# A change to a kernel

A Trainium2 kernel in raw Bass. Each change is traced through the code before it is run; then its result is given, and at the end why.

## The inputs

The reference program's inputs, by name, type and shape:

~~~text
x: float32 [6250, 256]
src: int32 [100000]
dst: int32 [100000]
edge_attr_4: float32 [100000, 4]
edge_attr_8: float32 [100000, 8]
node_vec1: float32 [6250, 1]
L0_gnn_W_gc: float32 [256, 256]
L0_gnn_b_gc: float32 [256]
L0_gnn_W_res: float32 [256, 256]
L0_gnn_b_res: float32 [256]
L0_gnn_Wg: float32 [256, 64]
L0_gnn_bg: float32 [64]
L0_gnn_w1: float32 [64, 256, 512]
L0_gnn_b1: float32 [64, 512]
L0_gnn_w2: float32 [64, 512, 256]
L0_gnn_b2: float32 [64, 256]
L0_gnn_gamma: float32 [256]
L0_gnn_beta: float32 [256]
L1_gnn_w_neigh: float32 [256, 256]
L1_gnn_w_self: float32 [256, 256]
L1_gnn_b_self: float32 [256]
L2_gnn_W_conv: float32 [256, 128]
L2_gnn_b_conv: float32 [128]
L2_gnn_W_lin: float32 [128, 256]
L2_gnn_b_lin: float32 [256]
L3_gnn_sc_w0: float32 [64, 64]
L3_gnn_sc_w1: float32 [64, 64]
L3_gnn_lin1_w0: float32 [64, 64]
L3_gnn_lin1_w1: float32 [64, 64]
L3_gnn_fc_w1: float32 [8, 64]
L3_gnn_fc_w2: float32 [64, 256]
L3_gnn_lin2_w00: float32 [64, 64]
L3_gnn_lin2_w01: float32 [64, 64]
L3_gnn_lin2_w10: float32 [64, 64]
L3_gnn_lin2_w11: float32 [64, 64]
~~~

## The kernel

This version passes the check below. Parts that the changes do not touch are left out, as marked.

~~~python
from contextlib import ExitStack
import numpy as np
import concourse.bass as bass
from concourse import mybir
F32 = mybir.dt.float32
I32 = mybir.dt.int32
U32 = mybir.dt.uint32
BF16 = mybir.dt.bfloat16
ALU = mybir.AluOpType
ACT = mybir.ActivationFunctionType
AX_X = mybir.AxisListType.X
ds = bass.ds
N = 6250
E = 100000
D = 256
P = 125
T = N // P
Q = 128
WIN = 128
WPI = 16
WINDOWS = -(-((E + T * (WIN - 1)) // WIN) // WPI) * WPI
STEPS = WINDOWS // WPI
CHUNKS = -(-E // WIN)
PAIRS = WINDOWS
LOADS_C = 8
WC = -(-CHUNKS // LOADS_C)
# ... lines 27 to 35 left out
GROUPS_W = 8
WG = WINDOWS // GROUPS_W
EC = E // P
X_EXP = 64
HID = 512
CAP = 1024
MT = -(-((2 * N + X_EXP * (Q - 1)) // Q) // 6) * 6
TOK_ROWS = MT * Q
MUL = 64
# ... lines 45 to 50 left out
class Chain:
    def __init__(self, eng, sem, base=0):
        self.eng, self.sem, self.base, self.n = eng, sem, base, 0
# ... lines 54 to 57 left out
def for_tiles(eng, count, body, ahead=(), ring=2, turns=False):
    def call(f, t, b, turn):
        f(t, b, turn if turns else is_zero(turn))
    def step(t, b, turn, last_b):
        for lead, f in ahead:
            if last_b is None or last_b + lead < ring:
                call(f, t + lead, (b + lead) % ring, turn + (b + lead) // ring)
        call(body, t, b, turn)
# ... lines 66 to 92 left out
def dram(nc, name, shape, dt=F32):
    return nc.dram_tensor(name, shape, dt, kind="Internal").ap()
MOST = 112
SPREAD = (slice(0, MOST), slice(MOST, P))
def bc(ap, axis, shape):
    return ap.unsqueeze(axis).broadcast_to(shape)
class Net:
    def __init__(self, nc, ctx, a):
        self.nc, self.a = nc, a
        def sb(name, shape, dt=F32):
            return ctx.enter_context(nc.sbuf_tensor(name, shape, dt))
        self.x = sb("x_res", [P, T, D])
        self.acc_full = sb("acc", [Q, T * 2 * D])
        self.acc = self.acc_full[0:P, :]
        self.src_c = sb("src_c", [Q, WC * LOADS_C], I32)
        self.dst_p = sb("dst_p", [Q, PAIRS])
        self.tables = sb("tables", [Q, 2 * WINDOWS], I32)
        self.win_tab = self.tables[0:1, :]
        self.tile_of_pair = self.tables[TILE_ROW:TILE_ROW + 1, 0:PAIRS]
        self.landed_of_pair = self.tables[MSG_ROW:MSG_ROW + 1, 0:PAIRS]
        self.slot_of_pair = self.tables[MSG_ROW:MSG_ROW + 1, PAIRS:2 * PAIRS]
        self.gate_of_group = self.tables[GATE_ROW:GATE_ROW + 1, 0:GATES]
        self.first_edge_p = sb("first_edge_p", [WG, GROUPS_W], I32)
        self.base_col_p = sb("base_col_p", [WG, GROUPS_W])
        self.src_w = dram(nc, "src_w", [Q, WINDOWS], I32)
        self.dst_w = dram(nc, "dst_w", [Q, WINDOWS])
        self.ident = sb("ident", [Q, Q])
        self.iota_i = sb("iota_i", [Q, MT])
        self.first_edge = sb("first_edge", [WG, GROUPS_W], I32)
        self.base_col = sb("base_col", [WG, GROUPS_W])
        self.below = sb("below", [P, T])
        self.flag = sb("flag", [1, 1], I32)
        self.edges = dram(nc, "edges", [EPAD, 2], I32)
        self.attr = dram(nc, "attr", [EPAD, 4])
        self.scal_t = dram(nc, "scal_t", [8, EPAD])
        self.b2_parts = dram(nc, "b2_parts", [3, X_EXP, D], BF16)
        self.edge_rows = dram(nc, "edge_rows", [EPAD, ROW])
        self.ones = sb("ones", [Q, Q])
        self.tri = sb("tri", [Q, Q])
        self.deg_out = sb("deg_out", [P, T])
        self.deg_in = sb("deg_in", [P, T])
        self.ra = sb("ra", [P, T])
        self.rb = sb("rb", [P, T])
        self.root_out = sb("root_out", [P, T])
        self.root_in = sb("root_in", [P, T])
        self.root_loop = sb("root_loop", [P, T])
        self.mean_in = sb("mean_in", [P, T])
        self.rc = sb("rc", [P, T])
        self.rstd = sb("rstd", [P, T])
        self.nmr = sb("nmr", [P, T])
        self.eps = sb("eps", [Q, 1])
        self.bank = [ctx.enter_context(nc.psum_tensor(f"bank{i}", [Q, 512], F32)) for i in range(8)]
        self.used = []
# ... lines 146 to 149 left out
class Phase:
    def __init__(self, net, name):
        self.net, self.nc, self.name = net, net.nc, name
        self.ctx = ExitStack()
        if len(net.used) > 100:
            self.nc.clear_and_free_semaphores(net.used)
            self.nc.all_engine_barrier()
            net.used = []
# ... lines 158 to 161 left out
    def sb(self, name, shape, dt=F32):
        return self.ctx.enter_context(self.nc.sbuf_tensor(f"{self.name}_{name}", shape, dt))
    def sem(self, name):
        sem = self.nc.alloc_semaphore(f"{self.name}_{name}")
        self.net.used.append(sem)
        return sem
# ... lines 168 to 181 left out
def split_node(step, dve, ids, tile, lane, whole, size=P):
    step(dve.tensor_copy(lane, ids))
    step(dve.tensor_scalar(whole, lane, 1.0 / size, None, ALU.mult))
    step(dve.tensor_copy(tile, whole))
    step(dve.scalar_tensor_tensor(lane, tile, -float(size), lane, ALU.mult, ALU.add))
    low = whole.bitcast(F32)
    step(dve.tensor_scalar(low, lane, 0.0, None, ALU.is_lt))
    step(dve.tensor_tensor(tile, tile, low, ALU.subtract))
    step(dve.scalar_tensor_tensor(lane, low, float(size), lane, ALU.mult, ALU.add))
# ... lines 191 to 199 stand in the diff
        next_dst = base[:, 2 * EC:3 * EC].bitcast(I32)
        tiles, lanes = base[:, 3 * EC:4 * EC], base[:, 4 * EC:5 * EC]
        whole = base[:, 5 * EC:6 * EC].bitcast(I32)
        dst_f, next_f = base[:, 6 * EC:7 * EC], base[:, 7 * EC:8 * EC]
        junk = base[:, 8 * EC:9 * EC]
        SCRATCH, SIGNS = 16, 4
        BY_SIGN = 26
        scratch = [base[:, (9 + k) * EC:(10 + k) * EC] for k in range(SCRATCH)]
# ... lines 208 to 219 stand in the diff
        b2, s_b2, s_b2_split = ph.sb("b2", [X_EXP, D]), ph.sem("b2"), ph.sem("b2_split")
        b2_parts = [ph.sb(f"b2_part{k}", [X_EXP, D], BF16) for k in range(3)]
        below, count = net.below, ph.sb("count", [P, T])
        bad = ph.sb("bad", [P, 1])
        col = ph.sb("col", [T, 8])
        coli = ph.sb("coli", [T, 1], I32)
        spare_at = (9 + SCRATCH + SIGNS) * EC
        iota_w = net.acc_full[:, spare_at:spare_at + WINDOWS]
# ... lines 228 to 232 left out
        number = ph.sb("number", [WG, GROUPS_W])
        ends, twice, twice_i, tops, floors = (ph.sb("ends", [T, 2]), ph.sb("twice", [T, 2]), ph.sb("twice_i", [T, 2], I32),
                                              ph.sb("tops", [T, 2]), ph.sb("floors", [T, 2]))
        pairs_of, skips, some = ph.sb("pairs_of", [T, 1]), ph.sb("skips", [T, 1]), ph.sb("some", [T, 1])
        skips_bc = ph.sb("skips_bc", [T, Q])
        pair_number = ph.sb("pair_number", [WG, GROUPS_W])
        s_pair, s_pair_end, s_pair_past, s_pair_sum = ph.sem("pair"), ph.sem("pair_end"), ph.sem("pair_past"), ph.sem("pair_sum")
        line = slice(MSG_ROW, MSG_ROW + 1)
# ... lines 241 to 251 stand in the diff
            @block.gpsimd
            def _(pool):
                pool.memset(net.ones[:, :], 1.0).then_inc(s_const, 1)
                pool.memset(net.eps[:, :], LN_EPS).then_inc(s_const, 1)
                pool.memset(zero[:, :], 0.0).then_inc(s_zero, 1)
                pool.iota(iota_w[:, :], [[1, WINDOWS]], base=0, channel_multiplier=0,
                          allow_small_or_imprecise_dtypes=True).then_inc(s_const, 1)
                pool.iota(net.iota_i[:, :], [[1, MT]], base=0, channel_multiplier=0,
# ... lines 260 to 272 left out
            def _(sp):
                dst, tail = a["dst"], (P - 1) * EC
                for of in SPREAD:
                    sp.dma_start(ids[1][of, :], dst.rearrange("(p c) -> p c", c=EC)[of, :]).then_inc(s_ids[1], 16)
                for of in (slice(0, MOST), slice(MOST, P - 1)):
                    sp.dma_start(next_dst[of, :],
                                 dst[1:tail + 1].rearrange("(p c) -> p c", c=EC)[of, :]).then_inc(s_ids[1], 16)
                sp.dma_start(next_dst[P - 1:P, 0:EC - 1], dst[tail + 1:E].unsqueeze(0)).then_inc(s_ids[1], 16)
                sp.dma_start(next_dst[P - 1:P, EC - 1:EC], dst[E - 1:E].unsqueeze(0)).then_inc(s_ids[1], 16)
                for of in SPREAD:
                    sp.dma_start(ids[0][of, :], a["src"].rearrange("(p c) -> p c", c=EC)[of, :]).then_inc(s_ids[0], 16)
# ... lines 284 to 286 left out
                sp.wait_ge(s_zero, 2)
                for g in range(2 * T // CLEAR):
                    for of in SPREAD:
                        sp.dma_start(outb[CLEAR * P * g:CLEAR * P * (g + 1), :].rearrange("(p r) d -> p (r d)", p=P)[of, :],
                                     zero[of, :]).then_inc(s_clear, 16)
# ... lines 292 to 297 left out
            def _(act):
                act.wait_ge(s_ids[1], 96)
# ... lines 300 to 308 left out
                        act.wait_ge(s_sign, n - SIGNS + 1)
                    act.activation(sign_scratch[n % SIGNS], dst_f, ACT.Sign, bias=middles[:, b:b + 1], scale=-1.0,
                                   accum_out=signs[:, b:b + 1]).then_inc(s_sign, 1)
                act.wait_ge(s_copies, 48)
# ... lines 313 to 321 stand in the diff
                dve.wait_ge(s_ids[1], 96)
                dve.tensor_copy(next_f, next_dst)
                dve.tensor_copy(dst_f, ids[1]).then_inc(s_float, 1)
                dve.wait_ge(s_float, 2)
# ... lines 326 to 339 left out
                step(dve.tensor_copy(col[:, 0:1], small[0:T, 0:1]))
                ceil_div(step, dve, col[:, 1:2], col[:, 0:1], WIN, coli[:, :], col[:, 2:3])
                dve.scalar_tensor_tensor(col[:, 3:4], col[:, 1:2], -float(WIN), col[:, 0:1],
                                         ALU.mult, ALU.add).then_inc(s_pairs, 1)
# ... lines 344 to 349 stand in the diff
                    dve.tensor_scalar(net.win_tab[0:1, of], tile_h[k][0:1, 0:HALF], float(T - 1), None, ALU.min)
                    dve.scalar_tensor_tensor(edge_row[:, of],
                                             iota_w[0:1, of], float(WIN), first_h[k][0:1, 0:HALF],
                                             ALU.mult, ALU.add).then_inc(s_edge, 1)
                dve.wait_ge(s_edge, 2)
                dve.tensor_scalar(net.win_tab[0:1, WINDOWS:2 * WINDOWS], edge_row[:, :], float(E), None, ALU.min)
                step(dve.tensor_tensor(first_col[:, :], number[:, :], by_window[0:WG, 0:GROUPS_W], ALU.add))
# ... lines 357 to 378 left out
                dve.wait_ge(s_pair_sum, 5 + 2 * GROUPS_W)
                dve.tensor_copy(net.gate_of_group, net.bank[7][GATE_ROW:GATE_ROW + 1, 0:GATES])
                for k in (0, 1):
# ... lines 382 to 384 left out
                    dve.tensor_tensor(chunk_row[:, of], iota_w[line, of], first_h[k][line, 0:HALF], ALU.add).then_inc(s_pair, 1)
# ... lines 386 to 389 left out
                step(dve.tensor_copy(over_row.bitcast(I32), scaled_row))
                step(dve.tensor_copy(scaled_row, over_row.bitcast(I32)))
                step(dve.scalar_tensor_tensor(chunk_row, scaled_row, -float(RING_C), chunk_row, ALU.mult, ALU.add))
                step(dve.tensor_scalar(over_row, chunk_row, 0.0, float(RING_C), ALU.is_lt, ALU.mult))
                dve.tensor_tensor(net.slot_of_pair, chunk_row, over_row, ALU.add)
                step(dve.tensor_tensor(pair_number[:, :], pair_number[:, :], by_window[0:WG, 2 * GROUPS_W:3 * GROUPS_W], ALU.add))
# ... lines 396 to 419 stand in the diff
                pe.wait_ge(s_below, BY_SIGN + 3)
                pe.matmul(small[0:T, 0:1], count[:, :], net.ones[0:P, 0:1], start=True, stop=True).then_inc(s_cnt, 1)
                pe.matmul(small[0:1, 2:3], bad[:, :], net.ones[0:P, 0:1], start=True, stop=True).then_inc(s_cnt, 1)
# ... lines 423 to 426 left out
                for k in (0, 1):
                    of = past[:, k * HALF:(k + 1) * HALF]
                    pe.matmul(tile_h[k][0:1, 0:HALF], net.ones[0:T, 0:1], of, start=True, stop=True).then_inc(s_sum, 1)
                    pe.matmul(first_h[k][0:1, 0:HALF], col[:, 3:4], of, start=True, stop=True).then_inc(s_sum, 1)
                for g in range(GROUPS_W):
                    of = past[:, WG * g:WG * (g + 1)]
                    pe.matmul(by_window[0:WG, g:g + 1], of, col[:, 3:4], start=True, stop=True).then_inc(s_sum, 1)
# ... lines 434 to 437 left out
                pe.matmul(net.bank[7][:, 0:GATES], net.ones[0:T, 0:Q], gate_in[:, :], start=True, stop=True).then_inc(s_pair_sum, 1)
                pe.wait_ge(s_pair_past, 1)
                for k in (0, 1):
                    of = past[:, k * HALF:(k + 1) * HALF]
                    pe.matmul(tile_h[k][:, 0:HALF], net.ones[0:T, 0:Q], of, start=True, stop=True).then_inc(s_pair_sum, 1)
                    pe.matmul(first_h[k][:, 0:HALF], skips_bc[:, :], of, start=True, stop=True).then_inc(s_pair_sum, 1)
                for g in range(GROUPS_W):
                    of, at = past[:, WG * g:WG * (g + 1)], 2 * GROUPS_W + g
# ... lines 446 to 465 stand in the diff
    dst = base[:, EC:2 * EC].bitcast(I32)
    tiles, lanes = base[:, 2 * EC:3 * EC], base[:, 3 * EC:4 * EC]
    whole, place = base[:, 4 * EC:5 * EC].bitcast(I32), base[:, 5 * EC:6 * EC]
    scal_rows = dram(nc, "scal_rows", [E, 8])
    of_column = "(p c) k -> p c k"
    sources = (a["edge_index"][0:E].rearrange(of_column, c=EC), a["edge_attr"][0:E].rearrange(of_column, c=EC),
               a["edge_attr_8"].rearrange(of_column, c=EC))
    targets = (net.edges, net.attr, scal_rows)
    with net.phase("group") as ph:
        count, offset, junk = ph.sb("count", [P, T]), ph.sb("offset", [P, T]), ph.sb("junk", [P, T])
        to = [ph.sb(f"to{b}", [P, 1], I32) for b in (0, 1)]
        rec = [(ph.sb(f"ids{b}", [P, 2], I32), ph.sb(f"attr{b}", [P, 4]), ph.sb(f"scal{b}", [P, 8])) for b in (0, 1)]
        rows = [ph.sb(f"rows{b}", [P, 8]) for b in (0, 1)]
        cols = [ph.sb(f"cols{b}", [8, P]) for b in (0, 1)]
        s_step, s_count, s_offset, s_place = ph.sem("step"), ph.sem("count"), ph.sem("offset"), ph.sem("place")
        s_rec, s_to, s_sent = [ph.sem("rec0"), ph.sem("rec1")], ph.sem("to"), [ph.sem("sent0"), ph.sem("sent1")]
        s_idle, s_grouped, s_rows = ph.sem("idle"), ph.sem("grouped"), [ph.sem("rows0"), ph.sem("rows1")]
        s_turned, s_flat, s_stored = ph.sem("turned"), ph.sem("flat"), [ph.sem("stored0"), ph.sem("stored1")]
        def unordered(eng):
            return eng.If(eng.value_load(net.flag[0:1, 0:1], min_val=0, max_val=E) > 0)
        with ph.block() as block:
            @block.vector
            def _(dve):
                with unordered(dve):
# ... lines 490 to 495 left out
                    dve.tensor_copy(offset[:, :], net.bank[0][0:P, 0:T]).then_inc(s_place, 1)
                    with dve.Fori(0, EC) as c:
                        dve.wait_ge(s_place, 2 * c + 1)
                        dve.scalar_tensor_tensor(junk[:, :], net.iota_i[0:P, 0:T], tiles[:, ds(c, 1)], offset[:, :],
                                                 ALU.is_equal, ALU.mult,
                                                 accum_out=place[:, ds(c, 1)]).then_inc(s_place, 1)
                        dve.wait_ge(s_place, 2 * c + 2)
                        dve.scalar_tensor_tensor(offset[:, :], net.iota_i[0:P, 0:T], tiles[:, ds(c, 1)], offset[:, :],
                                                 ALU.is_equal, ALU.add).then_inc(s_place, 1)
                    dve.wait_ge(s_place, 2 * EC + 1)
                    def stage(t, b, first):
                        if not first:
                            dve.wait_ge(s_sent[b], (t - b) * 24)
                        dve.tensor_copy(to[b][:, :], place[:, ds(t, 1)]).then_inc(s_to, 1)
                    for_tiles(dve, EC, stage)
                    def copy(t, b, first):
# ... lines 512 to 514 left out
                        dve.tensor_copy(cols[b][:, :], net.bank[b][0:8, 0:P]).then_inc(s_flat, 1)
                    for_tiles(dve, EC, copy)
            @block.tensor
            def _(pe):
                with unordered(pe):
                    pe.wait_ge(s_count, 1)
                    pe.matmul(net.bank[0][0:P, 0:T], net.tri[0:P, 0:P], count[:, :], start=True, stop=False,
                              skip_group_check=True)
                    pe.matmul(net.bank[0][0:P, 1:T], net.ones[0:P, 0:P], net.below[:, 0:T - 1], start=False, stop=True,
                              skip_group_check=True).then_inc(s_offset, 1)
                    def turn(t, b, first):
                        pe.wait_ge(s_rows[b], (t - b) * 8 + 16)
                        if not first:
                            pe.wait_ge(s_flat, t - 1)
                        pe.transpose(net.bank[b][0:8, 0:P], rows[b][:, :], net.ident[0:P, 0:P]).then_inc(s_turned, 1)
                    for_tiles(pe, EC, turn)
            @block.sync
            def _(sp):
                with unordered(sp):
                    def load(t, b, first):
                        if not first:
                            sp.wait_ge(s_sent[b], (t - b) * 24)
                        for r, of in zip(rec[b], sources):
                            sp.dma_start(r[:, :], of[:, ds(t, 1), :].rearrange("p c k -> p (c k)")).then_inc(s_rec[b], 16)
                    for_tiles(sp, EC, load)
                    def load_rows(t, b, first):
                        if not first:
                            sp.wait_ge(s_turned, t - 1)
                        sp.dma_start(rows[b][:, :], scal_rows[ds(P * t, P), :]).then_inc(s_rows[b], 16)
# ... lines 544 to 546 left out
            def _(pool):
                with unordered(pool):
# ... lines 549 to 557 left out
                    for b in (0, 1):
                        pool.wait_ge(s_sent[b], 24 * EC)
                    pool.sem_inc(s_grouped, 1)
            @block.scalar
            def _(act):
                with unordered(act):
                    def store(t, b, first):
                        act.wait_ge(s_flat, t + 1)
                        act.dma_start(net.scal_t[:, ds(P * t, P)], cols[b][:, :]).then_inc(s_stored[b], 16)
# ... lines 567 to 576 stand in the diff
        dst_w = [ph.sb(f"dst_w{g}", [WG, WIN]) for g in range(GROUPS_W)]
        dst_p = [ph.sb(f"dst_p{g}", [WG, WIN]) for g in range(GROUPS_W)]
        all_src = net.acc_full[:, 0:WINDOWS].bitcast(I32)
# ... lines 580 to 586 stand in the diff
            def _(pool):
                for g in range(GROUPS_W):
                    pool.indirect_dma_start(
                        out=got_p[g][:, :], out_offset=None, in_=net.edges[:, :],
                        in_offset=bass.IndirectOffsetOnAxis(ap=net.first_edge_p[:, g:g + 1], axis=0)).then_inc(s_got_p, 16)
                for g in range(GROUPS_W):
                    pool.indirect_dma_start(
                        out=got_w[g][:, :], out_offset=None, in_=net.edges[:, :],
                        in_offset=bass.IndirectOffsetOnAxis(ap=net.first_edge[:, g:g + 1], axis=0)).then_inc(s_got_w, 16)
            @block.sync
            def _(sp):
                sp.dma_start(got_c[:, :, :], net.edges[0:WC * LOADS_C * WIN, :].rearrange(
                    "(g l e) k -> l g (e k)", g=LOADS_C, l=WC)).then_inc(s_chunk, 16)
                sp.wait_ge(s_all, 2)
                sp.dma_start(net.src_w[:, :], all_src[:, :]).then_inc(s_kept, 16)
                sp.wait_ge(s_all, 4)
                sp.dma_start(net.dst_w[:, :], all_dst[:, :]).then_inc(s_kept, 16)
# ... lines 604 to 645 stand in the diff
HOT_W = 126
BLOCK = 4
def tiles_of(table, first):
    return table[ds(P * first, P * STORE), :].rearrange("(t p) d -> p t d", p=P)
def aggregate(net, tag, table, degrees=False, root=None, shift=None, batches=(0, 0), kept_hots=None):
    sums = D + 1 if degrees else D
    acc = net.acc_view(D)
    HOTS, HOT_AHEAD = 8, 6
    KEPT = 4
    BANKS = 4
    with net.phase(tag) as ph:
        msg = ph.sb("msg", [Q, RING_C, sums])
        hot = [ph.sb(f"hot{r}", [Q, HOT_W]) for r in range(HOTS)]
        if kept_hots is not None:
            free, size = net.acc_full[:, T * D:2 * T * D], BLOCK * HOT_W
            window_hots = [free[:, r * size:(r + 1) * size].rearrange("p (b n) -> p b n", n=HOT_W) for r in range(KEPT)]
            dst_w = free[:, KEPT * size:KEPT * size + WINDOWS]
# ... lines 663 to 665 left out
        s_hot, s_sum, s_add = ph.sem("hot"), ph.sem("sum"), ph.sem("add")
# ... lines 667 to 676 left out
        first_batch, count = batches
# ... lines 678 to 692 left out
        with ph.block() as block:
# ... lines 694 to 713 left out
            def _(dve):
# ... lines 715 to 722 left out
                def add(i, w, tile):
                    dve.wait_ge(s_sum, WPI * i + w + 1)
                    dve.wait_ge(s_add, WPI * i + w + BANKS)
                    row, bank = node_row(acc, tile), net.bank[w % BANKS]
# ... lines 727 to 730 left out
                def body(i, tile, last):
                    tiles = load_values(dve, net.tile_of_pair[:, WPI * i:WPI * (i + 1)], T - 1)
# ... lines 733 to 813 left out
            def _(act):
# ... lines 815 to 819 left out
                def keep(j, c):
                    n = BATCH * j + c
                    to, of = (m.rearrange("p (k h n) -> p k h n", k=2, h=2)
# ... lines 823 to 899 left out
def table_stage(net, tag, table, load, stage, products, scale, make_w=None, by=None, keep=True, clear=None,
                clear_sums=False, init=False, after=None, normed=False):
    RING = 2 * STORE
    with net.phase(tag) as ph:
# ... lines 904 to 907 left out
        turned, product, made, beside = net.bank[0:2], net.bank[2:4], net.bank[4], net.bank[5:7]
# ... lines 909 to 913 left out
        s_stored, s_clear, s_zero = [ph.sem("stored0"), ph.sem("stored1")], ph.sem("clear"), ph.sem("zero")
# ... lines 915 to 917 left out
        def cols(t):
# ... lines 919 to 985 left out
                def turn(t):
                    pe.wait_ge(s_staged, t + 1)
                    if t >= 2:
                        pe.wait_ge(s_copied, t - 1)
                    for c in (0, 1):
                        mm = pe.transpose(turned[t % 2][:, c * P:(c + 1) * P], rows[t % STORE][:, c * Q:(c + 1) * Q],
                                          net.ident[0:P, 0:P])
                    mm.then_inc(s_turned, 1)
# ... lines 994 to 1049 left out
def last_stage(net, sums, parts, out):
    RING = 3
    with net.phase("last") as ph:
        cols = [ph.sb(f"cols{b}", [Q, 4 * P]) for b in range(RING)]
        rows = [ph.sb(f"rows{b}", [P, STORE, D]) for b in (0, 1)]
        w = ph.sb("w", [Q, 2, MUL])
        turned, product = net.bank[0:RING], net.bank[RING:2 * RING]
# ... lines 1057 to 1078 left out
                def turn(t):
                    if t >= RING:
                        pe.wait_ge(s_copied, t - RING + 1)
                    of = node_row(sums, t)
                    for c in range(4):
                        mm = pe.transpose(turned[t % RING][:, c * P:(c + 1) * P], of[:, c * Q:(c + 1) * Q],
                                          net.ident[0:P, 0:P])
                    mm.then_inc(s_turned, 1)
# ... lines 1087 to 1116 left out
        for name, _, pairs in items:
# ... lines 1118 to 1123 left out
def row_of(vector, parts=P):
# ... lines 1125 to 1127 left out
def hold_clock(pe, net, count, width=512):
# ... lines 1129 to 1131 left out
def route(net, tokens, xm, logits, top, top_i, pick, twos, state):
    a = net.a
    RING = 4
    RANKED = 5
    with net.phase("route") as ph:
        cols = [ph.sb(f"cols{b}", [Q, 2 * P]) for b in range(RING)]
        wg, bg = ph.sb("wg", [Q, 2, X_EXP]), ph.sb("bg", [P, X_EXP])
        turned, product = net.bank[0:3], net.bank[3:6]
        s_w, s_clip, s_root, s_recip = ph.sem("w"), ph.sem("clip"), ph.sem("root"), ph.sem("recip")
        s_even, s_odd, s_scaled, s_kept = ph.sem("even"), ph.sem("odd"), ph.sem("scaled"), ph.sem("kept")
        s_turned, s_copied, s_product = ph.sem("turned"), ph.sem("copied"), ph.sem("product")
# ... lines 1143 to 1191 left out
                def turn(t):
                    sem, count = made(t)
                    pe.wait_ge(sem, count)
                    if t >= 3:
                        pe.wait_ge(s_copied, t - 2)
                    for c in (0, 1):
                        mm = pe.transpose(turned[t % 3][:, c * P:(c + 1) * P], node_row(xm, t)[:, c * Q:(c + 1) * Q],
                                          net.ident[0:P, 0:P])
                    mm.then_inc(s_turned, 1)
# ... lines 1201 to 1255 left out
def experts(net, tokens, outb):
    nc, a = net.nc, net.a
    xm = net.acc_view(D)
    with ExitStack() as ctx:
        def sb(name, shape, dt=F32):
            return ctx.enter_context(nc.sbuf_tensor(f"moe_{name}", shape, dt))
        mask = sb("mask", [P, T, X_EXP])
        top = sb("top", [P, T, 8])
# ... lines 1264 to 1272 left out
        pick = choosing.enter_context(nc.sbuf_tensor("moe_pick", [P, T, X_EXP, 2], BF16))
# ... lines 1274 to 1276 left out
        with net.phase("rank") as ph:
# ... lines 1278 to 1282 left out
            tiles, ends, start, zero = (ph.sb(name, [P, X_EXP]) for name in ("tiles", "ends", "start", "zero"))
# ... lines 1284 to 1290 left out
            GROUP, RING = 4, 3
# ... lines 1292 to 1308 left out
                ph.sem(name) for name in ("step", "diff", "exp", "ends", "end_col", "end", "past", "rows"))
            by_row, by_turn, small, exp_h = net.bank[4], net.bank[5], net.bank[2], net.bank[3]
            with ph.block() as block:
# ... lines 1312 to 1352 left out
                def _(dve):
# ... lines 1354 to 1404 left out
                    row_of, turn = by_row[:, 0:MT], by_turn[:, 0:MT]
# ... lines 1406 to 1418 left out
        with net.phase("ffn") as ph:
            R = RING = 6
            KD, KH = D // Q, HID // Q
# ... lines 1422 to 1430 left out
            cols = [ph.sb(f"cols{r}", [Q, KD, Q]) for r in (0, 1)]
            hid = [ph.sb(f"hid{r}", [Q, KH, Q]) for r in (0, 1)]
            res = [ph.sb(f"res{r}", [Q, D]) for r in (0, 1)]
            turned, hidden, product = net.bank[0:2], net.bank[2:4], net.bank[4:6]
            s_w = [ph.sem(f"w{r}") for r in range(R)]
            s_in = [ph.sem(f"in{r}") for r in range(R)]
            s_turned, s_copied, s_hidden, s_gelu = ph.sem("turned"), ph.sem("copied"), ph.sem("hidden"), ph.sem("gelu")
            s_product, s_res, s_stored = ph.sem("product"), ph.sem("res"), [ph.sem("st0"), ph.sem("st1")]
            s_idle = ph.sem("idle")
            with ph.block() as block:
# ... lines 1441 to 1479 left out
                def _(pe):
                    def turn(t, b, turn):
                        loaded(pe, s_in, b, turn)
                        if not (is_zero(turn) and b < 2):
                            pe.wait_ge(s_copied, t - 1)
                        for c in range(KD):
                            mm = pe.transpose(turned[b % 2][:, c * Q:(c + 1) * Q], rows[b % R][:, c * Q:(c + 1) * Q],
                                              net.ident[:, :])
                        mm.then_inc(s_turned, 1)
                    def up(t, b, turn):
# ... lines 1490 to 1493 left out
                        for j in range(KH):
                            for c in range(KD):
                                mm = pe.matmul(hidden[b % 2][:, j * Q:(j + 1) * Q], w1[b % R][:, c, j * Q:(j + 1) * Q],
# ... lines 1497 to 1539 left out
        with net.phase("take") as ph:
# ... lines 1541 to 1548 left out
            s_sums, s_var, s_root, s_step = ph.sem("sums"), ph.sem("var"), ph.sem("root"), ph.sem("step")
            first, sums, squares = net.bank[0], net.bank[1], net.bank[2]
# ... lines 1551 to 1612 left out
def tensor_product_edges(net, table, kept_hots, src_w):
    acc = net.acc_view(2 * D)
    R, RW, RM, RB = 12, 6, 3, 4
    with net.phase("tp") as ph:
# ... lines 1617 to 1619 left out
        hot = [ph.sb(f"hot{r}", [Q, BLOCK, HOT_W]) for r in range(RB)]
# ... lines 1621 to 1624 left out
        s_hot = [ph.sem(f"hot{r}") for r in range(RB)]
        s_hots, s_msg, s_sum, s_add = ph.sem("hots"), ph.sem("msg"), ph.sem("sum"), ph.sem("add")
        banks = net.bank
        with ph.block() as block:
# ... lines 1629 to 1659 left out
            def _(act):
                for w in range(WINDOWS):
                    if w % BLOCK == 0:
                        act.wait_ge(s_hot[w // BLOCK % RB], 16 * (w // BLOCK // RB) + 16)
# ... lines 1664 to 1671 left out
            def _(pe):
                for w in range(WINDOWS):
                    if w >= len(banks):
                        pe.wait_ge(s_add, w - len(banks) + 1)
                    if w % BLOCK == 0:
                        pe.wait_ge(s_hot[w // BLOCK % RB], 16 * (w // BLOCK // RB) + 16)
                    pe.wait_ge(s_msg, w + 1)
                    m, out = msg[w % RM], banks[w % len(banks)][0:P, :].rearrange("p (b n) -> p b n", n=MUL)
                    pe.matmul(out[:, 0:8:2, :], hot[w // BLOCK % RB][:, w % BLOCK, 0:P], m[:, 0:4, :], start=True, stop=False,
                              skip_group_check=True)
                    pe.wait_ge(s_hots, w + 1)
                    for c in range(3):
                        mm = pe.matmul(out[:, 1:4 + 2 * c:2 + 2 * c, :], hots[w % RM][:, c, :], m[:, 4 + c:8:3 - c, :],
                                       start=False, stop=(c == 2), skip_group_check=True)
                    mm.then_inc(s_sum, 1)
            @block.vector
            def _(dve):
                def stage(w):
                    if w % WPI == 0:
                        dve.tensor_copy(idx[w // WPI % 2][:, :].bitcast(F32),
                                        src_w[:, w:w + WPI].bitcast(F32)).then_inc(s_idx, 1)
                def multiply(w):
# ... lines 1694 to 1702 left out
                    dve.tensor_tensor(quad, bc(wv[:, 2:4, :], 2, [Q, 2, 3, MUL]),
                                      bc(sv[:, 1:4, :], 1, [Q, 2, 3, MUL]), ALU.mult).then_inc(s_msg, 1)
                tiles = {}
                def add(w):
# ... lines 1707 to 1712 left out
                    row = node_row(acc, tiles[w % WPI])
                    dve.tensor_tensor(row, row, banks[w % len(banks)][0:P, :], ALU.add).then_inc(s_add, 1)
                staggered(WINDOWS, (18, stage), (2, multiply), (0, add))
def gnn_kernel(nc, a, out):
    with ExitStack() as ctx:
        net = Net(nc, ctx, a)
        table0, table1 = dram(nc, "table0", [N, D]), dram(nc, "table1", [N, D])
# ... lines 1720 to 1728 stand in the diff
            return act.activation(rows[:, :], node_row(net.x, t), ACT.Relu, bias=net.nmr[:, ds(t, 1)],
                                  scale=net.rstd[:, ds(t, 1)])
        def two_products(pe, cols, po, beside):
            for c in (0, 1):
                mm = pe.matmul(po[0:P, 0:D], cols[:, c * P:(c + 1) * P], net.got["w"][:, c, :], start=(c == 0), stop=(c == 1))
            return mm
# ... lines 1735 to 1746 left out
        def conv_then_lin(pe, made):
            for c in (0, 1):
                mm = pe.matmul(made[:, c * D:(c + 1) * D], net.got["conv_t"][:, c * Q:(c + 1) * Q], net.got["lin"][:, :],
# ... lines 1750 to 1758 left out
        src_w = ctx.enter_context(nc.sbuf_tensor("all_src_w", [Q, WINDOWS], I32))
        load_node_attr(net, src_w)
        parts = "p (u c) -> p c u"
# ... lines 1762 to 1767 left out
        def products3(pe, cols, po, beside):
            w = net.got["w"]
            for c in (0, 1):
                of = cols[:, c * P:(c + 1) * P]
                pe.matmul(po[0:P, c * Q:(c + 1) * Q], of, w[:, c, :], start=(c == 0), stop=True, skip_group_check=True)
                mm = pe.matmul(beside[0:P, c * Q:(c + 1) * Q], of, w[:, 2 + c, :], start=(c == 0), stop=True,
                               skip_group_check=True)
# ... lines 1775 to 1787 left out
def root_of_degree(net, tag, degree, wanted):
    with net.phase(tag) as ph:
        s_clip, s_root, s_step = ph.sem("clip"), ph.sem("root"), ph.sem("step")
# ... lines 1791 to 1848 left out
    for k, (top, low) in enumerate((("lin1_w0", "lin1_w1"), ("lin1_w1", "lin1_w1"), ("sc_w0", "sc_w1"), ("sc_w1", "sc_w1"))):
# ... lines 1850 to 1863 left out
~~~

## The check

Each version is built for the chip and then run in the instruction-level simulator with its race detector on. The run must end, and the outputs must be finite and agree with the reference within bounds. A version can fail by a data race, a semaphore race, a deadlock, NaN or inf, wrong values, a read of memory that it has not written, or a refusal by the build. The simulator fills memory that was never written with NaN and refuses most reads of bytes that still belong to an earlier tile.

## Change 1, to the kernel above

~~~diff
--- before.py
+++ after.py
@@ -191,9 +191,17 @@
     step(dve.tensor_scalar(low, lane, float(size), None, ALU.is_ge))
     step(dve.tensor_tensor(tile, tile, low, ALU.add))
     step(dve.scalar_tensor_tensor(lane, low, -float(size), lane, ALU.mult, ALU.add))
-def prepare(net, outb):
+COLS = 8
+class Sources:
+    def __init__(self, nc, ctx):
+        def sb(name, shape, dt=BF16):
+            return ctx.enter_context(nc.sbuf_tensor(f"sources_{name}", shape, dt))
+        self.tiles, self.lanes, self.numbers = sb("tiles", [P, EC]), sb("lanes", [P, EC]), sb("numbers", [P, P, 2])
+        self.lane_hot = [sb(f"lane_hot{k}", [P, COLS // 2, P, 2]) for k in (0, 1)]
+        self.tile_hot = [sb(f"tile_hot{k}", [P, COLS // 2, T, 2]) for k in (0, 1)]
+        self.zero, self.by_tile = sb("zero", [P, P]), sb("by_tile", [T, P], F32)
+def prepare(net, outb, sources):
     a = net.a
-    COLS = 8
     with net.phase("prep") as ph:
         base = net.acc
         ids = [base[:, k * EC:(k + 1) * EC].bitcast(I32) for k in (0, 1)]
@@ -208,12 +216,6 @@
         sign_scratch = [base[:, (9 + SCRATCH + k) * EC:(10 + SCRATCH + k) * EC] for k in range(SIGNS)]
         middles, signs, s_sign = ph.sb("middles", [P, T]), ph.sb("signs", [P, T]), ph.sem("sign")
         s_float = ph.sem("float")
-        tiles_bf, lanes_bf = ph.sb("tiles_bf", [P, EC], BF16), ph.sb("lanes_bf", [P, EC], BF16)
-        iota_bf = ph.sb("iota_bf", [P, P, 2], BF16)
-        lane_hot = [ph.sb(f"lane_hot{k}", [P, COLS // 2, P, 2], BF16) for k in (0, 1)]
-        tile_hot = [ph.sb(f"tile_hot{k}", [P, COLS // 2, T, 2], BF16) for k in (0, 1)]
-        zero_bf = ph.sb("zero_bf", [P, P], BF16)
-        by_tile, s_by_tile = ph.sb("by_tile", [T, P]), ph.sem("by_tile")
         CLEAR = 20
         zero, s_clear = ph.sb("zero", [P, CLEAR * D]), ph.sem("clear")
         bounds = ph.sb("bounds", [P, T])
@@ -241,11 +243,11 @@
         chunk_row = net.acc_full[line, 9 * EC:9 * EC + PAIRS]
         scaled_row, over_row = (net.acc_full[line, 9 * EC + k * PAIRS:9 * EC + (k + 1) * PAIRS] for k in (1, 2))
         s_const, s_x, s_ids = ph.sem("const"), ph.sem("x"), [ph.sem("src"), ph.sem("dst")]
-        s_step, s_hot, s_used, s_hist = ph.sem("step"), ph.sem("hot"), ph.sem("used"), ph.sem("hist")
+        s_step = ph.sem("step")
         s_below, s_cnt, s_pairs, s_end = ph.sem("below"), ph.sem("cnt"), ph.sem("pairs"), ph.sem("end")
         s_edge = ph.sem("edge")
         s_past, s_sum, s_copies, s_zero = ph.sem("past"), ph.sem("sum"), ph.sem("copies"), ph.sem("zero")
-        hist, tile_h, first_h = net.bank[0], net.bank[1:3], net.bank[3:5]
+        tile_h, first_h = net.bank[1:3], net.bank[3:5]
         small, by_window = net.bank[5], net.bank[6]
         HALF = WINDOWS // 2
         with ph.block() as block:
@@ -313,9 +315,9 @@
             @block.vector
             def _(dve):
                 step = Chain(dve, s_step)
-                dve.memset(zero_bf[:, :], 0.0).then_inc(s_zero, 1)
+                dve.memset(sources.zero[:, :], 0.0).then_inc(s_zero, 1)
                 dve.wait_ge(s_const, 9)
-                dve.tensor_copy(iota_bf[:, :, :], bc(net.iota_i[0:P, 0:P], 2, [P, P, 2]))
+                dve.tensor_copy(sources.numbers[:, :, :], bc(net.iota_i[0:P, 0:P], 2, [P, P, 2]))
                 dve.tensor_scalar(middles[:, :], net.iota_i[0:P, 0:T], float(P), float(P) - 0.5, ALU.mult,
                                   ALU.add).then_inc(s_float, 1)
                 step(dve.tensor_scalar(bounds[:, :], net.iota_i[0:P, 0:T], float(P), float(P), ALU.mult, ALU.add))
@@ -344,6 +346,10 @@
                 dve.wait_ge(s_end, 1)
                 step(dve.tensor_tensor(col[:, 4:5], small[0:T, 1:2], col[:, 1:2], ALU.add))
                 dve.tensor_scalar(past[:, :], iota_w[0:T, :], col[:, 4:5], None, ALU.is_ge).then_inc(s_past, 1)
+                dve.wait_ge(s_ids[0], 32)
+                split_node(step, dve, ids[0], tiles, lanes, whole)
+                dve.tensor_copy(sources.tiles[:, :], tiles)
+                dve.tensor_copy(sources.lanes[:, :], lanes)
                 dve.wait_ge(s_sum, 4 + 2 * GROUPS_W)
                 for k in (0, 1):
                     of = slice(k * HALF, (k + 1) * HALF)
@@ -396,24 +402,6 @@
                 step(dve.tensor_scalar(pair_number[:, :], pair_number[:, :], float(CHUNKS), float(WIN), ALU.min, ALU.mult))
                 dve.tensor_copy(net.first_edge_p[:, :], pair_number[:, :])
                 dve.tensor_scalar(net.base_col_p[:, :], by_window[0:WG, 3 * GROUPS_W:4 * GROUPS_W], float(P), None, ALU.mult)
-                dve.wait_ge(s_ids[0], 32)
-                split_node(step, dve, ids[0], tiles, lanes, whole)
-                dve.tensor_copy(tiles_bf[:, :], tiles)
-                step(dve.tensor_copy(lanes_bf[:, :], lanes))
-                def one_hots(hot, of, cols, size):
-                    pairs = of[:, cols].rearrange("p (c two) -> p c two", two=2)
-                    return dve.tensor_tensor(hot[:, :, :, :], bc(pairs, 2, [P, COLS // 2, size, 2]),
-                                             bc(iota_bf[:, 0:size, :], 1, [P, COLS // 2, size, 2]), ALU.is_equal)
-                with dve.Fori(0, EC // COLS // 2) as g:
-                    for k in (0, 1):
-                        dve.wait_ge(s_used, 2 * g + 1 + k)
-                        cols = ds(COLS * (2 * g + k), COLS)
-                        one_hots(lane_hot[k], lanes_bf, cols, P).then_inc(s_hot, 1)
-                        one_hots(tile_hot[k], tiles_bf, cols, T).then_inc(s_hot, 1)
-                dve.wait_ge(s_hist, 1)
-                dve.tensor_copy(by_tile[:, :], hist[0:T, 0:P]).then_inc(s_by_tile, 1)
-                dve.wait_ge(s_hist, 2)
-                dve.tensor_scalar(net.deg_out[:, :], hist[0:P, P:P + T], 1.0, None, ALU.max)
             @block.tensor
             def _(pe):
                 pe.wait_ge(s_const, 9)
@@ -446,20 +434,6 @@
                     pe.matmul(by_window[0:WG, at:at + 1], of, skips[:, :], start=True, stop=True).then_inc(s_pair_sum, 1)
                     pe.matmul(by_window[0:WG, GROUPS_W + at:GROUPS_W + at + 1], of, net.ones[0:T, 0:1],
                               start=True, stop=True).then_inc(s_pair_sum, 1)
-                pe.wait_ge(s_zero, 2)
-                pe.matmul(hist[0:T, 0:P], zero_bf[:, 0:T], zero_bf[:, :], start=True, stop=False,
-                          skip_group_check=True).then_inc(s_used, 2)
-                with pe.Fori(0, EC // COLS // 2) as g:
-                    for k in (0, 1):
-                        pe.wait_ge(s_hot, 4 * g + 2 + 2 * k)
-                        for j in range(COLS):
-                            mm = pe.matmul(hist[0:T, 0:P], tile_hot[k][:, j // 2, :, j % 2], lane_hot[k][:, j // 2, :, j % 2],
-                                           start=False, stop=False, skip_group_check=True)
-                        mm.then_inc(s_used, 1)
-                pe.matmul(hist[0:T, 0:P], zero_bf[:, 0:T], zero_bf[:, :], start=False, stop=True,
-                          skip_group_check=True).then_inc(s_hist, 1)
-                pe.wait_ge(s_by_tile, 1)
-                pe.transpose(hist[0:P, P:P + T], by_tile[:, :], net.ident[0:T, 0:T]).then_inc(s_hist, 1)
 def group_edges(net):
     nc, a = net.nc, net.a
     base = net.acc
@@ -567,10 +541,10 @@
                     for_tiles(act, EC, store)
                     for b in (0, 1):
                         act.wait_ge(s_stored[b], 8 * EC)
-def load_windows(net):
+def load_windows(net, sources):
     with net.phase("windows") as ph:
-        got_p = [ph.sb(f"got_p{g}", [WG, 2 * WIN], I32) for g in range(GROUPS_W)]
-        got_w = [ph.sb(f"got_w{g}", [WG, 2 * WIN], I32) for g in range(GROUPS_W)]
+        got_p, got_w = ([net.acc_full[0:WG, 2 * WINDOWS + (k * GROUPS_W + g) * 2 * WIN:2 * WINDOWS + (k * GROUPS_W + g + 1) * 2 * WIN]
+                         .bitcast(I32) for g in range(GROUPS_W)] for k in (0, 1))
         got_c = ph.sb("got_c", [WC, LOADS_C, 2 * WIN], I32)
         src_c = [ph.sb(f"src_c{g}", [WC, WIN]) for g in range(LOADS_C)]
         src_w = [ph.sb(f"src_w{g}", [WG, WIN]) for g in range(GROUPS_W)]
@@ -580,7 +554,12 @@
         all_dst = net.acc_full[:, WINDOWS:2 * WINDOWS]
         s_chunk, s_got_p, s_got_w, s_flat, s_turned = ph.sem("chunk"), ph.sem("got_p"), ph.sem("got_w"), ph.sem("flat"), ph.sem("turned")
         s_all, s_kept = ph.sem("all"), ph.sem("kept")
-        to_src_c, to_dst_p, to_src_w, to_dst_w = (net.bank[2 * k:2 * k + 2] for k in range(4))
+        to_src_c, to_dst_p, to_src_w = (net.bank[2 * k:2 * k + 2] for k in range(3))
+        to_dst_w, hist, turned = to_src_c, net.bank[6], net.bank[7]
+        s_hot, s_used, s_hist, s_by_tile, s_read = (ph.sem("hot"), ph.sem("used"), ph.sem("hist"), ph.sem("by_tile"),
+                                                    ph.sem("read"))
+        GROUPS = EC // COLS
+        FIRST = (9, 15, 18, 24, 28, 30)
         HALF, HALF_C = WINDOWS // 2, WC * LOADS_C // 2
         with ph.block() as block:
             @block.gpsimd
@@ -604,42 +583,82 @@
                 sp.wait_ge(s_kept, 32)
             @block.vector
             def _(dve):
+                def one_hots(hot, of, g, size):
+                    pairs = of[:, COLS * g:COLS * (g + 1)].rearrange("p (c two) -> p c two", two=2)
+                    return dve.tensor_tensor(hot[:, :, :, :], bc(pairs, 2, [P, COLS // 2, size, 2]),
+                                             bc(sources.numbers[:, 0:size, :], 1, [P, COLS // 2, size, 2]), ALU.is_equal)
+                def count(first, end):
+                    for g in range(first, end):
+                        dve.wait_ge(s_used, g + 1)
+                        one_hots(sources.lane_hot[g % 2], sources.lanes, g, P).then_inc(s_hot, 1)
+                        one_hots(sources.tile_hot[g % 2], sources.tiles, g, T).then_inc(s_hot, 1)
+                count(0, FIRST[0])
                 dve.wait_ge(s_chunk, 16)
                 for g in range(LOADS_C):
                     dve.tensor_copy(src_c[g][:, :], got_c[:, g, 0::2]).then_inc(s_flat, 1)
+                count(FIRST[0], FIRST[1])
                 dve.wait_ge(s_got_p, 16 * GROUPS_W)
                 for g in range(GROUPS_W):
                     dve.tensor_scalar(dst_p[g][:, :], got_p[g][:, 1::2], net.base_col_p[:, g:g + 1], None,
                                       ALU.subtract).then_inc(s_flat, 1)
                 dve.wait_ge(s_turned, LOADS_C)
                 for k in (0, 1):
-                    dve.tensor_copy(net.src_c[:, k * HALF_C:(k + 1) * HALF_C], to_src_c[k][:, 0:HALF_C])
+                    dve.tensor_copy(net.src_c[:, k * HALF_C:(k + 1) * HALF_C], to_src_c[k][:, 0:HALF_C]).then_inc(s_read, 1)
+                count(FIRST[1], FIRST[2])
                 dve.wait_ge(s_turned, LOADS_C + GROUPS_W)
                 for k in (0, 1):
                     dve.tensor_copy(net.dst_p[:, k * HALF:(k + 1) * HALF], to_dst_p[k][:, 0:HALF])
+                count(FIRST[2], FIRST[3])
                 dve.wait_ge(s_got_w, 16 * GROUPS_W)
                 for g in range(GROUPS_W):
                     dve.tensor_copy(src_w[g][:, :], got_w[g][:, 0::2]).then_inc(s_flat, 1)
                 for g in range(GROUPS_W):
                     dve.tensor_scalar(dst_w[g][:, :], got_w[g][:, 1::2], net.base_col[:, g:g + 1], None,
                                       ALU.subtract).then_inc(s_flat, 1)
+                count(FIRST[3], FIRST[4])
                 dve.wait_ge(s_turned, LOADS_C + 2 * GROUPS_W)
                 for k in (0, 1):
                     dve.tensor_copy(all_src[:, k * HALF:(k + 1) * HALF], to_src_w[k][:, 0:HALF]).then_inc(s_all, 1)
+                count(FIRST[4], FIRST[5])
                 dve.wait_ge(s_turned, LOADS_C + 3 * GROUPS_W)
                 for k in (0, 1):
                     dve.tensor_copy(all_dst[:, k * HALF:(k + 1) * HALF], to_dst_w[k][:, 0:HALF]).then_inc(s_all, 1)
+                count(FIRST[5], GROUPS)
+                dve.wait_ge(s_hist, 1)
+                dve.tensor_copy(sources.by_tile[:, :], hist[0:T, 0:P]).then_inc(s_by_tile, 1)
+                dve.wait_ge(s_hist, 2)
+                dve.tensor_scalar(net.deg_out[:, :], turned[0:P, 0:T], 1.0, None, ALU.max)
             @block.tensor
             def _(pe):
-                n = 0
-                for of, to, width, parts in ((src_c, to_src_c, WC, LOADS_C), (dst_p, to_dst_p, WG, GROUPS_W),
-                                             (src_w, to_src_w, WG, GROUPS_W), (dst_w, to_dst_w, WG, GROUPS_W)):
+                def count(first, end):
+                    for g in range(first, end):
+                        pe.wait_ge(s_hot, 2 * g + 2)
+                        for j in range(COLS):
+                            mm = pe.matmul(hist[0:T, 0:P], sources.tile_hot[g % 2][:, j // 2, :, j % 2],
+                                           sources.lane_hot[g % 2][:, j // 2, :, j % 2], start=False, stop=False,
+                                           skip_group_check=True)
+                        mm.then_inc(s_used, 1)
+                def turn(of, to, width, parts, before):
                     for g in range(parts):
-                        n += 1
-                        pe.wait_ge(s_flat, n)
+                        pe.wait_ge(s_flat, before + g + 1)
                         k, c = divmod(g, parts // 2)
                         pe.transpose(to[k][:, width * c:width * (c + 1)], of[g][:, :],
                                      net.ident[0:width, 0:width]).then_inc(s_turned, 1)
+                pe.matmul(hist[0:T, 0:P], sources.zero[:, 0:T], sources.zero[:, :], start=True, stop=False,
+                          skip_group_check=True).then_inc(s_used, 2)
+                count(0, FIRST[0])
+                turn(src_c, to_src_c, WC, LOADS_C, 0)
+                count(FIRST[0], FIRST[1])
+                turn(dst_p, to_dst_p, WG, GROUPS_W, LOADS_C)
+                count(FIRST[1], FIRST[3])
+                turn(src_w, to_src_w, WG, GROUPS_W, LOADS_C + GROUPS_W)
+                pe.wait_ge(s_read, 2)
+                turn(dst_w, to_dst_w, WG, GROUPS_W, LOADS_C + 2 * GROUPS_W)
+                count(FIRST[3], GROUPS)
+                pe.matmul(hist[0:T, 0:P], sources.zero[:, 0:T], sources.zero[:, :], start=False, stop=True,
+                          skip_group_check=True).then_inc(s_hist, 1)
+                pe.wait_ge(s_by_tile, 1)
+                pe.transpose(turned[0:P, 0:T], sources.by_tile[:, :], net.ident[0:T, 0:T]).then_inc(s_hist, 1)
 def node_row(view, t):
     return view[:, ds(t, 1), :].rearrange("p a d -> p (a d)")
 STORE = 5
@@ -1720,9 +1739,11 @@
         table2, table3 = dram(nc, "table2", [N, D]), dram(nc, "table3", [N, D])
         tokens, outb = dram(nc, "tokens", [N, D]), dram(nc, "expert_rows", [2 * N + TOK_ROWS, D])
         kept_hots = dram(nc, "kept_hots", [WINDOWS // BLOCK, Q, BLOCK * HOT_W])
-        prepare(net, outb)
-        group_edges(net)
-        load_windows(net)
+        with ExitStack() as counting:
+            sources = Sources(nc, counting)
+            prepare(net, outb, sources)
+            group_edges(net)
+            load_windows(net, sources)
         acc512 = net.acc_view(2 * D)
         sums, rest = net.acc[:, 0:T * D], net.acc[:, T * D:2 * T * D]
         def relu_norm(act, t, rows):
~~~

### Trace

1. The hunks, in order.
- `prepare` signature: `COLS` becomes global. A `Sources` class holds tiles, lanes, numbers, two `lane_hot`, two `tile_hot`, zero and by_tile.
- The same buffers leave the prep phase, with `s_by_tile`.
- `s_hot`, `s_used`, `s_hist` and `hist` (bank 0) leave prep.
- The DVE memset and iota copy target `sources.zero` and `sources.numbers`.
- `split_node` on `ids[0]` moves up, behind the `past` write.
- The DVE one-hot loop, the PE histogram loop and the `deg_out` write leave prep.
- `load_windows`: `got_p` and `got_w` become slices of `acc_full`. `to_dst_w` shares banks 0 and 1, `hist` is bank 6, `turned` is bank 7, and five semaphores are new.
- DVE and PE bodies there interleave counting with transposes.
- `gnn_kernel` wraps three calls in an ExitStack.

2. Constants. EC = 800, T = 50 and GROUPS = 100. (100000 + 6350)//128 = 830, so WINDOWS = 832 and WG = 104. CHUNKS = 782 and WC = 98. `FIRST` is (9, 15, 18, 24, 28, 30).

3. Space. Sources per partition: 1600 + 1600 + 500 + 4000 + 1600 + 250 + 500 = 10050 bytes. Prep held the same buffers before, so its sum is unchanged. The windows phase loses 16 tiles of 1024 bytes (16384) and gains 10050, so it shrinks. Group holds only small phase tiles in its printed lines. Space closes.

4. Do the `acc_full` slices overlap? `all_src` is 0:832 and `all_dst` 832:1664. `got_p` starts at 1664, and `got_w[7]` ends at 1664 + 16·256 = 5760, below 25600. The slices are disjoint. Group uses columns up to 4800 in an earlier phase. `[0:WG]` is 104 partitions from 0, the partition step is one row, and the inner run is 256 contiguous int32, so the indirect gather sees the same `[104, 256]` shape. `got_p[g][:, 1::2]` gives 128 elements, matching `dst_p[g]`.

5. Who writes each source buffer before the reads? `sources.zero` comes from the memset, `sources.numbers` from the copy after `s_const` 9, and tiles and lanes from the two copies after `split_node`, whose last op is a `step`. All are in prep and read two phases later. Does the lost `step` on the lanes copy matter? It served same-phase reads by `one_hots`, which are gone. The phase exit is left out, but `net.first_edge_p` and `net.base_col_p`, written last in prep, cross the same boundary. bf16 holds 0..124 exactly, so equality tests stay exact.

6. Is the moved split safe? It waits for `s_ids[0]` 32, the two SPREAD loads, which SP issues without needing anything from this point of DVE. It writes columns 3EC:6EC. `dst_f` is 6EC:7EC, scratch starts at 9EC, `iota_w` at 23200, and `chunk_row` at 9EC, so printed concurrent readers are untouched. `edge_row` and `past` are declared in lines left out, so their placement is not shown. The removed PE wait `s_zero` 2 goes with its matmul. SP still waits for 2, supplied by Pool's memset and DVE's memset.

7. Does grouping disturb the count? `group_edges` reorders edges through its own buffers and the sources stay in `sources`. A histogram of source nodes does not depend on order. No printed line of group reads `deg_out`.

8. Ring semaphores. The zero matmul raises `s_used` to 2. DVE group 0 waits for 1 and group 1 for 2. Group 2, reusing slot 0, waits for 3, reached when PE's group 0 finishes. Group 99 waits for 100, which is 2 + 98, so group 97, the last user of slot 1, is finished. PE group g waits for `s_hot` 2g+2: group 0 needs 2, group 50 needs 102, group 99 needs 200, and DVE adds exactly 200. Each semaphore has one incrementing engine. The increment sits on the eighth matmul, and the Trainium skill's TensorE page says matmuls complete in program order, so earlier reads are over.

9. Can the differing orders deadlock?
- DVE runs 0..8, flat to 8, then 9..14. Group 11 needs `s_used` 12, PE's group 9, which follows the `src_c` transposes needing flat 8. Those were issued earlier.
- DVE then reaches flat 16 and waits for `s_turned` 8, given before PE's group 9.
- DVE group 17 needs 18, PE's group 15, which follows the `dst_p` transposes needing flat 16. Available.
- `s_turned` 16 is given before PE's group 15. DVE groups 18..23 need at most PE's group 21, within PE's `count(15, 24)`.
- DVE then raises flat to 32. Group 26 needs 27, PE's group 24, behind the `src_w` and `dst_w` transposes. These need flat 32 and `s_read` 2, both issued before.
- DVE waits for 24 and 32 turned in its groups up to 30; PE gives these before its group 24. From 30 to 99 the pair runs in lockstep.
- Tail: `s_hist` 1, then `s_by_tile` 1, then `s_hist` 2. No cycle.

10. Banks. `src_c` fills 4·98 = 392 columns of each of banks 0 and 1, and window tables fill 416, under 512. Is the reuse of 0 and 1 safe? Both DVE copies out of `to_src_c` carry `.then_inc(s_read, 1)`, and `pe.wait_ge(s_read, 2)` precedes `turn(dst_w, ...)`. While DVE reads 2 and 3, PE may write 4, 5, 0, 1 or 6. While DVE reads 4 and 5 after `s_turned` 24, PE writes only bank 6. DVE reads 0 and 1 again after 32, when only bank 6 remains in use. No shared bank.

11. Could an interleaved transpose clear the histogram's bits? The skill's PSUM page limits the clearing to the written bank and quadrants. Transposes go to banks 0 to 5 while bank 6 accumulates. `start=True` is used once there, over `hist[0:50, 0:125]`; the loop adds with `start=False`, covering the same region. The final transpose goes to bank 7, after the group closed.

12. Tail shapes. `by_tile` is `[50, 125]` F32, copied after `s_hist` 1. The transpose into `turned[0:125, 0:50]` uses a 50 by 50 identity, which fits. `deg_out` is `[125, 50]`, clipped after `s_hist` 2. Flat numbering: `before` is 0, 8, 16 and 24, so the waits run 1..32 in DVE's order: src_c, dst_p, src_w, dst_w. `s_all` still rises to 2 and then 4.

13. Lifetime. `Sources` is entered before the three phases and closed after the last, and `all_src_w` is allocated later, so release is in stack order. The histogram operands keep their earlier patterns, dtypes and engines, and all one-hot access patterns fit 125 partitions.

14. Weighing. No fault is found in the printed lines. The riskiest new access is the rewrite of banks 0 and 1 by the `dst_w` transposes, closed by `pe.wait_ge(s_read, 2)`. The next is the mismatched interleave around groups 24 to 30, closed by DVE issuing all 32 flats before group 24. What remains open is only left-out placement in prep. The forecast is a pass.

Verdict before the run: it passes the check (chance of passing: 87 in 100).

### Result

The version passed the check.

## Why change 1 passed

A near version was refused by the build:

~~~text
AssertionError: ran out of SBUF while allocating tensor windows_src_w4 (dt.float32[104, 128]); need 512B, have 192B (base=229152, top=229344)
  line 1882, in kernel: gnn_kernel(nc, a, out)
  line 1746, in gnn_kernel: load_windows(net, sources)
  line 550, in load_windows: src_w = [ph.sb(f"src_w{g}", [WG, WIN]) for g in range(GROUPS_W)]
  line 163, in sb: return self.ctx.enter_context(self.nc.sbuf_tensor(f"{self.name}_{name}", shape, dt))
~~~

From that version to this one:

~~~diff
--- before.py
+++ after.py
@@ -544,6 +544,6 @@
 def load_windows(net, sources):
     with net.phase("windows") as ph:
-        got_p = [ph.sb(f"got_p{g}", [WG, 2 * WIN], I32) for g in range(GROUPS_W)]
-        got_w = [ph.sb(f"got_w{g}", [WG, 2 * WIN], I32) for g in range(GROUPS_W)]
+        got_p, got_w = ([net.acc_full[0:WG, 2 * WINDOWS + (k * GROUPS_W + g) * 2 * WIN:2 * WINDOWS + (k * GROUPS_W + g + 1) * 2 * WIN]
+                         .bitcast(I32) for g in range(GROUPS_W)] for k in (0, 1))
         got_c = ph.sb("got_c", [WC, LOADS_C, 2 * WIN], I32)
         src_c = [ph.sb(f"src_c{g}", [WC, WIN]) for g in range(LOADS_C)]
~~~

The rule that decides this is the builder's SBUF limit, and it comes from the message: top=229344. The SBUF page gives about 208 KiB usable, 224 KiB active less the 16 KiB DMA scratch; the message's base and top govern here.

`Sources` stays open across `prepare`, `group_edges` and `load_windows`, so its 10050 bytes per partition now also lie under the windows phase. The near version kept `got_p` and `got_w` as 16 tiles of 2·128·4 = 1024 bytes, 16384 in all. It stopped at `windows_src_w4` with base=229152, needing 512 with 192 left. Still to come were 4 `src_w`, 8 `dst_w` and 8 `dst_p` tiles, 20·512 = 10240 bytes, which would end at 239392, 10048 over.

The passing version cuts both lists out of `net.acc_full`. The same point then stands at 229152 − 16384 = 212768, and the remaining tiles end at 223008, 6336 below the top (computed; the run prints no total).

The borrowed columns are free: `all_src` and `all_dst` take 0 to 1664, the views take 1664 to 5760, and the row has 25600. The kernel before the change had no `Sources` under this phase: 239392 less at least 10050 (any padding of those tiles would add to it) is at most 229342, which fits.

The trace in hindsight. The forecast was right. Step 3 decided the space question: 16384 bytes leave the windows phase and 10050 enter. Step 4 showed that the new slices overlap nothing.

Step 10 is false in one place: "While DVE reads 2 and 3, PE may write 4, 5, 0, 1 or 6". The `src_w` transposes need `s_flat` 17 or more, and DVE raises that only after those reads, so PE can write only bank 6 then. Its conclusion of no shared bank holds.

Step 14 ranked the banks first and did not name space, where the near version broke. Steps 5 and 6 rested partly on left-out lines (the phase exit, and the places of `edge_row` and `past`); the pass settles both for the simulator only. A chip was not run.

To carry over. When a change keeps buffers alive across later phases, add their bytes to each of those phases, and check that any storage borrowed to make room is disjoint from what that phase already uses.
